# A change to a kernel

A Trainium2 kernel in raw Bass. Each change is traced through the code before it is run; then its result is given, and at the end why.

## The inputs

From the reference program:

~~~python
kernel_name = 'mk_seq_preln_d1_jaxref_r8_62a4be'
~~~

The reference program's inputs, by name, type and shape:

~~~text
L0_attn_hidden_states: float32 [8, 512, 128]
L0_attn_Wq: float32 [128, 1024]
L0_attn_Wk: float32 [128, 1024]
L0_attn_Wv: float32 [128, 1024]
L0_attn_Wo: float32 [1024, 128]
L0_attn_rel_bias: float32 [32, 16]
L0_ffn_keys: float32 [16, 128]
L0_ffn_w1: float32 [16, 512, 128]
L0_ffn_b1: float32 [16, 512]
L0_ffn_w2: float32 [16, 128, 512]
L0_ffn_b2: float32 [16, 128]
L0_ffn_rw: float32 [16, 128]
L0_ffn_rb: float32 [16]
~~~

## The kernel

This version passes the check below. Parts that the changes do not touch are left out, as marked.

~~~python
from contextlib import ExitStack
import concourse.bass as bass
from concourse import mybir
F32 = mybir.dt.float32
F32R = mybir.dt.float32r
BF16 = mybir.dt.bfloat16
U32 = mybir.dt.uint32
I32 = mybir.dt.int32
ALU = mybir.AluOpType
ACT = mybir.ActivationFunctionType
AX = mybir.AxisListType
P = 128
DH = 64
TC = 4
TOP = 4
# ... lines 16 to 22 stand in the diff
    LAST = NB - 1
    NCH = T // P
    H = wq.shape[1] // DH
    NPR = H // 2
    NE = rb.shape[1]
    F = experts.shape[2] * P // (P + D + 1)
    FC = F // P
    NBUCKET = rel_bias.shape[0]
    ROLL = 2 * S
    STRIP = S + (TC - 1) * P
    NEAR = 3 * P
    FAR = (STRIP - NEAR) // 2
    VW = 2 * P
    TILES = 2 * TC
    CHUNKS = NPR * TILES
    VISITS = NPR * TC
    BK = P // TC
    BC = 2
    BLK = BC * P
    REGION = T + BLK
    UN = 8
    NBLK = (T * TOP + NE * (BLK - 1)) // BLK
# ... lines 45 to 64 stand in the diff
        def sem(name):
            return ctx.enter_context(nc.semaphore(name))
        x_all = sb("x_all", [P, NCH, D])
        idn = sb("idn", [P, P])
# ... lines 69 to 73 left out
        xt = sb("xt", [P, S])
# ... lines 75 to 77 left out
        rk = sb("rk", [P, NE])
        lrow = sb("lrow", [P, NE])
# ... lines 80 to 99 stand in the diff
        idxf = sb("idxf", [P, TC, TOP])
        diff = sb("diff", [P, TC, TOP])
        ev = sb("ev", [P, TC, TOP])
        esum = sb("esum", [P, TC])
        einv = sb("einv", [P, TC])
        wt = sb("wt", [P, NCH, TOP])
        picked = sb("picked", [P, TC, TOP, NE])
        mask = sb("mask", [P, TC, NE], BF16)
        ones_bf = sb("ones_bf", [P, P], BF16)
        before_bf = sb("before_bf", [P, P], BF16)
# ... lines 110 to 113 left out
        PROBS = 2 * TC * S
        AHEAD = max(0, NE * EW - (H - 2) * STRIP)
        shared = sb("shared", [P, AHEAD + H * STRIP + PROBS])
# ... lines 117 to 148 left out
        y_dram = nc.dram_tensor("y_dram", [TOP * T, D], F32, kind="Internal").ap()
        y_rows = y_dram.rearrange("(n p k c) d -> n p k c d", p=P, k=TOP, c=TC)
        banks = [ctx.enter_context(nc.psum_tensor(f"bank{n}", [P, 512], F32)) for n in range(8)]
        ps_s, ps_t, ps_a, ps_o = banks[0:4], banks[4:6], banks[6], banks[7]
        ld_x0, ld_x1, ld_x, ld_c, ld_i, ld_w = sem("ld_x0"), sem("ld_x1"), sem("ld_x"), sem("ld_c"), sem("ld_i"), [sem(f"ld_w{n}") for n in "kqv"]
        ld_wo, roll_st, ld_strip = sem("ld_wo"), sem("roll_st"), [sem(f"ld_strip{g}") for g in range(H // TC)]
        ld_r, one_rdy, bf_rdy = sem("ld_r"), sem("one_rdy"), sem("bf_rdy")
# ... lines 156 to 165 left out
        t_rdy, pt_cp = sem("t_rdy"), sem("pt_cp")
        tr_rdy, pt_wr, pt_rd = sem("tr_rdy"), [sem(f"pt_wr{v}") for v in range(2)], [sem(f"pt_rd{v}") for v in range(2)]
        c_rdy, c_cp, o_rdy, res_rdy = (sem(n) for n in ("c_rdy", "c_cp", "o_rdy", "res_rdy"))
        k2_rdy, kk_rdy, rk_rdy, lc_rdy = sem("k2_rdy"), sem("kk_rdy"), sem("rk_rdy"), sem("lc_rdy")
        st2, mv2, ve2, rstd2, xn2 = (sem(n) for n in ("st2", "mv2", "ve2", "rstd2", "xn2"))
        xt2_rdy, xcp_rdy, l_rdy, lg_rdy, top_rdy, idx_rdy = (sem(n) for n in (
            "xt2_rdy", "xcp_rdy", "l_rdy", "lg_rdy", "top_rdy", "idx_rdy"))
        diff_rdy, idxf_rdy, ev_rdy, es_rdy, ei_rdy, wt_rdy = (sem(n) for n in (
            "diff_rdy", "idxf_rdy", "ev_rdy", "es_rdy", "ei_rdy", "wt_rdy"))
# ... lines 175 to 181 stand in the diff
        w1_hi = sb("w1_hi", [P, 2, F], F32R)
        w1_lo = sb("w1_lo", [P, 2, F], F32R)
        xb = sb("xb", [P, UN, BC, D + 1])
        home = sb("home", [P, UN, BC], I32)
        act_h = sb("act_h", [P, 2, FC, BLK])
        yb = sb("yb", [P, UN, BC, D])
# ... lines 188 to 212 stand in the diff
        hh_rdy, gelu_rdy = sem("hh_rdy"), sem("gelu_rdy")
# ... lines 214 to 220 stand in the diff
            return strips[:, first:end, a * (FAR + NEAR):a * (FAR + NEAR) + FAR]
        def far_bias(a, first, end):
            return far_sb[:, a, first:end].unsqueeze(2).broadcast_to([P, end - first, FAR])
# ... lines 224 to 229 left out
        def route_bank(n):
            return ps_a if n == LAST else ps_t[1]
# ... lines 232 to 268 left out
        SCATTERS = TC * TOP
# ... lines 270 to 317 left out
        def route_dve(dve, n, stage_no):
# ... lines 319 to 358 left out
            elif stage_no == 12:
                dve.wait_ge(ei_rdy, n + 1)
                dve.tensor_tensor(wt[:, bass.ds(n * TC, TC), :], ev[:], einv[:].unsqueeze(2).broadcast_to([P, TC, TOP]),
                                  ALU.mult).then_inc(wt_rdy, 1)
# ... lines 363 to 372 stand in the diff
            elif stage_no == 15:
                dve.wait_ge(sel_rdy, n + 1)
                dve.tensor_reduce(slotf[:], picked[:], AX.X, ALU.add).then_inc(slotf_rdy, 1)
            else:
                dve.wait_ge(slotf_rdy, n + 1)
# ... lines 378 to 418 stand in the diff
        ROUTE_PE_MID = {3: 1, 4: 2}
# ... lines 420 to 431 left out
        def starts(m, lag):
            return not isinstance(m, int) or m >= lag
# ... lines 434 to 440 stand in the diff
            def load(it):
                load_at(eng, regs, table, it)
            for j in range(made, UN):
                step(j, j)
            for it in range(1, PEEL // UN):
                keep()
# ... lines 447 to 453 stand in the diff
                    keep()
# ... lines 455 to 460 stand in the diff
                step(REST * UN + j, j)
            drain()
        TAIL_PE = {6: 0, 7: 1, 9: 2}
# ... lines 464 to 473 stand in the diff
            sp.dma_start(x_all[:, 0:TC, :], x[0:S].rearrange("(n p) d -> p n d", p=P)).then_inc(ld_x0, 16)
            sp.dma_start(onehot_sb, onehot.rearrange("n (a m) -> n a m", a=2)).then_inc(ld_c, 16)
            sp.dma_start(rb_sb[:], rel_bias).then_inc(ld_c, 16)
            sp.dma_start(idn[:], ident).then_inc(ld_i, 16)
# ... lines 478 to 486 left out
            def load_expert(e):
                sp.dma_start(params[:, e * EW:e * EW + B2], experts[e]).then_inc(ld_ex, 16)
                sp.dma_start(params[:, e * EW + B2:(e + 1) * EW], b2[e:e + 1, :].broadcast_to([P, D])).then_inc(ld_ex, 16)
# ... lines 490 to 499 stand in the diff
                load_strips(g)
# ... lines 501 to 520 left out
            def load_table():
                sp.wait_ge(c_rdy, NB * NPR)
                sp.dma_start(pad_sb[:], pad).then_inc(ld_pad, 16)
# ... lines 524 to 531 stand in the diff
                sp.wait_ge(pad_rdy, 1)
                for e in range(NE):
                    if e % 4 == 0:
                        sp.load(ends_at, pad_at[0:1, e:e + 4])
                    end = sp.snap(ends_at[e % 4], min_val=0, max_val=NE * REGION - BLK)
                    sp.dma_start(xs_dram[bass.ds(end, BLK), :].rearrange("(p c) d -> p (c d)", c=BC), pad_sb[:])\
                        .then_inc(pads_sent, 16)
            def block_rows(m, j):
# ... lines 540 to 543 left out
                if not isinstance(m, int) or m >= UN:
                    sp.wait_ge(xbt_rdy, m - UN + 1)
# ... lines 546 to 551 stand in the diff
                for parity in range(2):
                    sp.wait_ge(sent[parity], NB * SENT)
                sp.wait_ge(pads_sent, NE * 16)
            def first_rows():
                sp.wait_ge(k_rdy, NB * NPR)
# ... lines 557 to 562 left out
            def step(b, i):
                turn_weights(b, i)
                n = b * NPR + i + 1
                if 2 <= n < NB:
                    sp.dma_start(x_all[:, n * TC:(n + 1) * TC, :],
                                 x[n * S:(n + 1) * S].rearrange("(n p) d -> p n d", p=P)).then_inc(ld_x, 16)
                if b == LAST:
                    sp.wait_ge(neg_rdy, LAST * CHUNKS + (i + 1) * TILES)
                for _ in range(2 if b == LAST else 1 if b == 1 else 0):
                    if loaded[0] < NE and (loaded[0] + 1) * EW <= free_to(b, i):
                        load_expert(loaded[0])
# ... lines 574 to 598 stand in the diff
            def rsqrt(n):
# ... lines 600 to 608 left out
            def step(b, i):
                for v in range(TC):
                    normalise_probs(b, i, v)
                    if b == 0 and i < NPR // 2:
                        a, h = v % 2, H // 2 + 2 * i + v // 2
                        pool.tensor_copy(far_strips(a, h, h + 1), far_bias(a, h, h + 1)).then_inc(far_late, 1)
                    if (i, v) == (0, 3) and b < LAST:
                        rsqrt(b + 1)
                    for n, q in scatters_at(b, i, v):
                        route_pool(pool, n, q)
                    if exists(b - 1):
                        for stage_no in ROUTE_POOL.get((i, v), ()):
                            route_pool(pool, b - 1, stage_no)
# ... lines 622 to 628 left out
            def block_out(m, j):
# ... lines 630 to 632 left out
                for c in range(BC):
                    pool.indirect_dma_start(y_dram, bass.IndirectOffsetOnAxis(ap=home[:, j, c:c + 1], axis=0), yb[:, j, c, :],
                                            None, bounds_check=last_row, oob_is_err=False).then_inc(y_sent[j], 16)
                if isinstance(m, int):
# ... lines 637 to 649 stand in the diff
                act.wait_ge(xt_rdy, n + 1)
                act.activation(xnt_hi[:], ps_t[1][:], ACT.Copy).then_inc(xhi_rdy, 1)
            def keys_hi(b, i, bank):
# ... lines 653 to 696 left out
            def step(b, i):
                one, two, up = before(b, i, 1), before(b, i, 2), pair_after(b, i, 1)
                if exists(two[0]):
                    context(*two)
                if i == NPR - 1 and b < LAST:
                    tokens_hi(b + 1)
                exps(b, i, 0, 0)
                exps(b, i, 0, 1)
                if exists(one[0]):
                    weights_t(*one, 2, 0)
                if (b, i) == (0, 0):
                    values(0, 0, ps_t[1])
                if goes_on(up[0]):
                    values(*up, ps_a)
                if exists(one[0]):
                    weights_t(*one, 2, 1)
                    weights_t(*one, 3, 0)
                if goes_on(up[0]):
                    queries_hi(*up, ps_a)
                if exists(one[0]):
                    weights_t(*one, 3, 1)
                if goes_on(up[0]):
                    keys_hi(*up, ps_t[0])
                exps(b, i, 1, 0)
                if i in ROUTE_ACT and exists(b - 1):
                    route_act(act, b - 1, ROUTE_ACT[i])
                exps(b, i, 1, 1)
                if (b, i) == (LAST, NPR - 1):
                    act.wait_ge(at_rdy, 2)
                    load_at(act, at, par_at, 0)
                exps(b, i, 2, 0)
                exps(b, i, 2, 1)
                exps(b, i, 3, 0)
                if (b, i) == (LAST, NPR - 1):
                    act.wait_ge(ld_ex, LD_EX)
                    expert_hi(0, 0)
                    turned_hi(0, 0)
                exps(b, i, 3, 1)
# ... lines 735 to 769 left out
            queries_hi(0, 0, ps_o)
            weights_hi(1, OTHERS)
# ... lines 772 to 783 stand in the diff
                dve.wait_ge(xhi_rdy, n + 1)
                dve.tensor_tensor(xnt_lo[:], ps_t[1][:], xnt_hi[:].bitcast(F32), ALU.subtract).then_inc(xlo_rdy, 1)
            def keys_lo(b, i, bank):
# ... lines 787 to 836 left out
            def extras(b, i):
# ... lines 838 to 852 left out
                        tokens_lo(b + 1)
# ... lines 854 to 859 stand in the diff
                    dve.wait_ge(ld_x1, 16)
# ... lines 861 to 864 left out
                if exists(b - 1):
                    if i == 1:
# ... lines 867 to 924 stand in the diff
                dve.tensor_tensor(xbt_lo[:, q % 2, :], ps_xt[:, 0:BLK], xbt_hi[:, q % 2, :].bitcast(F32),
                                  ALU.subtract).then_inc(xblo_rdy, 1)
# ... lines 927 to 942 left out
            def block_dve(m, j):
                turned_lo(m, j)
                expert_lo(m, j)
# ... lines 946 to 958 stand in the diff
                scores(b, i, 0, 1)
                extras(b, i)
                reciprocal(b, i, 0)
                scores(b, i, 1, 0)
                scores(b, i, 1, 1)
                turn_blocks(b, i, 0)
                if goes_on(up[0]):
                    queries_lo(*up, ps_a)
                    keys_lo(*up, ps_t[0])
                scores(b, i, 2, 0)
                reciprocal(b, i, 1)
                scores(b, i, 2, 1)
                scores(b, i, 3, 0)
                turn_blocks(b, i, 1)
                scores(b, i, 3, 1)
                reciprocal(b, i, 2)
                late_extras(b, i)
                if (b, i) == (LAST, NPR - 1):
                    turned_lo(0, 0)
                reciprocal(b, i, 3)
# ... lines 979 to 1002 left out
            keys_lo(0, 0, ps_s[2])
# ... lines 1004 to 1019 stand in the diff
                pe.wait_ge(xn_rdy, (n + 1) * TC)
                for c in range(TC):
                    mm = pe.transpose(ps_t[1][:, c * P:(c + 1) * P], xn[:, c, :], idn[:])
                mm.then_inc(xt_rdy, 1)
# ... lines 1024 to 1087 left out
            def project_out(b, i):
# ... lines 1089 to 1091 left out
                for c in range(TC):
                    mm = pe.matmul(ps_o[:, c * D:(c + 1) * D], ctxt[:, c * P:(c + 1) * P], wo_sb[:, i, :],
# ... lines 1094 to 1100 left out
            def aside_mid(b, i):
                if (b, i) == (0, 1):
# ... lines 1103 to 1105 left out
                    pe.matmul(ps_t[1][:, 0:NE], ones[:], keys2[:], start=True, stop=True).then_inc(kk_rdy, 1)
                if i in ROUTE_PE_MID and exists(b - 1):
                    pe.wait_ge(pt_cp, 4 * (b * NPR + i))
                    route_pe(pe, b - 1, ROUTE_PE_MID[i])
# ... lines 1110 to 1115 stand in the diff
                    pe.wait_ge(bf_rdy, 1)
                    pe.wait_ge(lc_rdy, 1)
                if i in ROUTE_PE_MID and exists(b - 1):
                    if ROUTE_PE_MID[i] == 1:
# ... lines 1120 to 1125 stand in the diff
                if not isinstance(m, int) or m >= 1:
                    pe.wait_ge(xblo_rdy, m)
                pe.wait_ge(ld_xb[j], 16 * (m // UN + 1) if isinstance(m, int) else (m - j) * (16 // UN) + 16)
                for c in range(BC):
                    mm = pe.transpose(ps_xt[:, c * P:(c + 1) * P], xb[:, j, c, 0:D], idn[:])
                mm.then_inc(xbt_rdy, 1)
            def hidden(m, q):
# ... lines 1133 to 1137 left out
                for f in range(FC):
                    to, units = hidden_bank(q, f), slice(f * P, (f + 1) * P)
                    pe.matmul(to, w1_lo[:, q % 2, units], hi, start=True, stop=False)
                    pe.matmul(to, w1_hi[:, q % 2, units], lo, start=False, stop=False)
                    mm = pe.matmul(to, w1_hi[:, q % 2, units], hi, start=False, stop=True)
                    if f % BCH == BCH - 1:
                        mm.then_inc(hh_rdy, 1)
            def second(m, q):
# ... lines 1146 to 1149 left out
                for c in range(BC):
                    for f in range(FC):
                        mm = pe.matmul(ps_y[:, c * D:(c + 1) * D], act_h[:, q % 2, f, c * P:(c + 1) * P],
                                       params[:, bass.ds(w + (W2 + f * D), D)], start=(f == 0), stop=(f == FC - 1))
                mm.then_inc(y_mm, 1)
            def block_pe(m, j):
                turn(m, j)
                if isinstance(m, int) and m in TAIL_PE:
# ... lines 1158 to 1163 stand in the diff
                    second(m - LAG, j - LAG)
            def blocks_end():
                hidden(NBLK - 1, END - 1)
                second(NBLK - 2, END - 2)
                second(NBLK - 1, END - 1)
            def step(b, i):
# ... lines 1170 to 1237 left out
            for a, m in ((0, 0), (1, ROLL // 2 - 1)):
                mm = pe.matmul(ps_t[0][:, a * H:(a + 1) * H], onehot_sb[:, a, m:m + 1].broadcast_to([NBUCKET, P]), rb_sb[:],
# ... lines 1240 to 1247 left out
            project_q(0, ps_o)
            pe.wait_ge(roll_cp, 2)
            pe.wait_ge(far_cp, 1)
# ... lines 1251 to 1257 stand in the diff
    import concourse.bacc as bacc
    from concourse.bass_utils import run_bass_kernel_spmd
    a = {k: np.asarray(v) for k, v in inputs.items()}
    hs = a["L0_attn_hidden_states"]
    B, S, D = hs.shape
    NBUCKET, H = a["L0_attn_rel_bias"].shape
    E, F, _ = a["L0_ffn_w1"].shape
# ... lines 1265 to 1267 left out
    exact = half // 2
# ... lines 1269 to 1272 left out
    onehot = (np.arange(NBUCKET)[:, None] == bucket[None, :]).astype(f32)
    batch, chunk = np.divmod(np.arange(B * S // 128), 4)
    home_row = (((batch[:, None] * 128 + np.arange(128)[:, None, None]) * 4 + np.arange(4)) * 4 + chunk[:, None])
# ... lines 1276 to 1291 stand in the diff
        "b2": a["L0_ffn_b2"],
        "keys_t": a["L0_ffn_keys"].T, "rw_t": a["L0_ffn_rw"].T,
        "rb": a["L0_ffn_rb"].reshape(1, E),
# ... lines 1295 to 1303 left out
~~~

## The check

Each version is built for the chip and then run in the instruction-level simulator with its race detector on. The run must end, and the outputs must be finite and agree with the reference within bounds. A version can fail by a data race, a semaphore race, a deadlock, NaN or inf, wrong values, a read of memory that it has not written, or a refusal by the build. The simulator fills memory that was never written with NaN and refuses most reads of bytes that still belong to an earlier tile. The race detector takes semaphore waits and drains, with what follows from them, as order. Queue order serves between TensorE's matmuls and transposes, except in the row-tile case below; on another engine it does not order a compute instruction's write after an earlier compute instruction's read, whatever the distance. It also counts as data races, when nothing orders them, two engines on one PSUM bank and 32-partition quadrant, reads included; two matmuls from different row tiles of one tiling mode into one bank and quadrant; and two Pool instructions in which different Q7 cores both read or both write the same 16 partitions, the cores being counted from each operand's start partition. A wait on an engine's compute instruction covers its earlier compute instructions. Most reads of SBUF or PSUM bytes last written under another tensor's name are refused, padding included.

## Change 1, to the kernel above

~~~diff
--- before.py
+++ after.py
@@ -16,7 +16,7 @@
 EPS = 1e-5
 BIG = 3.0e38
 def layer_kernel(nc, x, wq, wk, wv, wo, rel_bias, onehot, ident, expert_no, before_tok, region, home_row, pad,
-                 block_no, upto, seg_row, par_step, experts, b2, keys_t, rw_t, rb, out):
+                 block_no, segs, experts, b2, keys_t, rw_t, rb, out):
     T, D = x.shape
     S = TC * P
     NB = T // S
@@ -45,20 +45,23 @@
     NTAB = -(-NBLK // UN) * UN
     REST = (NBLK - 1) // UN
     END = NBLK - REST * UN
-    NSEG = 2 * NE
     EARLY = 4 * UN
-    assert EARLY <= ((T - 2 * S) * TOP - NE * (BLK - 1)) // BLK
+    FULL = NB - 2
+    assert EARLY <= (FULL * S * TOP - NE * (BLK - 1)) // BLK
+    NLATE = NTAB - EARLY
     PEEL = 3 * UN
     LEAD = 4
     LAG = 2
     BCH = 512 // BLK
     W2, B1, B2 = F, 2 * F, 2 * F + FC
     EW = B2 + D
-    CH_D = TC // 2
-    SUM_D, SUM_P = TOP * CH_D, TOP
-    YB = 4
+    SUMS = TOP * TC
+    YB = 2
+    JOIN = NBLK - (NB - 2) * TOP
     LD_EX = NE * 2 * 16
-    LD_R = 10 * 16
+    LD_R = 9 * 16
+    SLOT, SHIFT = REGION // BLK, BLK.bit_length() - 1
+    assert REGION % BLK == 0
     with ExitStack() as ctx:
         def sb(name, shape, dt=F32, stack=ctx):
             return stack.enter_context(nc.sbuf_tensor(name, shape, dt))
@@ -80,20 +83,20 @@
         lconst = sb("lconst", [P, NE])
         ones = sb("ones", [P, P])
         eno = sb("eno", [P, NE])
-        region_sb = sb("region_sb", [P, NE])
-        carry = sb("carry", [P, NE])
+        hist = sb("hist", [P, NB + 1, NE])
+        segs_sb = sb("segs_sb", [P, 5])
         home_sb = sb("home_sb", [P, NCH, TOP])
-        blkno_sb = sb("blkno_sb", [1, NTAB])
-        upto_sb = sb("upto_sb", [1, NE, NE])
+        blkno_sb = sb("blkno_sb", [P, NLATE])
         par_at = sb("par_at", [1, NTAB], I32)
         row_at = sb("row_at", [1, NTAB], I32)
-        nblk = sb("nblk", [1, NSEG])
-        nblk_i = sb("nblk_i", [1, NE], I32)
-        fill = sb("fill", [1, NE], I32)
-        ends16 = sb("ends16", [1, NE])
-        jump16 = sb("jump16", [1, NE])
-        eob = sb("eob", [1, EARLY])
-        hops16 = sb("hops16", [1, EARLY])
+        fill = sb("fill", [P, 3], I32)
+        level = sb("level", [P, 3])
+        count = sb("count", [P, 1], BF16)
+        start = sb("start", [P, 1])
+        first, ends, base = sb("first", [P, 1]), sb("ends", [P, 1]), sb("base", [P, 1])
+        done = sb("done", [P, 2])
+        within = sb("within", [P, NLATE])
+        row_of = sb("row_of", [P, NLATE])
         lg = sb("lg", [P, TC, NE])
         top = sb("top", [P, TC, 8])
         idx = sb("idx", [P, TC, 8], U32)
@@ -175,7 +178,8 @@
         pick_rdy, mask_rdy, rank_rdy, free_rdy, carry_rdy, sel_rdy, slotf_rdy, slot_rdy = (sem(n) for n in (
             "pick_rdy", "mask_rdy", "rank_rdy", "free_rdy", "carry_rdy", "sel_rdy", "slotf_rdy", "slot_rdy"))
         copy_rdy, sent = sem("copy_rdy"), [sem("sent_even"), sem("sent_odd")]
-        ld_ex, tab, at_rdy = sem("ld_ex"), sem("tab"), sem("at_rdy")
+        ld_ex, at_rdy, no_done, caps_rdy = sem("ld_ex"), sem("at_rdy"), sem("no_done"), sem("caps_rdy")
+        plan_mm, planned = [sem(f"plan_mm{a}") for a in range(2)], [sem(f"planned{a}") for a in range(2)]
         attn.close()
         xbt_hi = sb("xbt_hi", [P, 2, BLK], F32R)
         xbt_lo = sb("xbt_lo", [P, 2, BLK], F32R)
@@ -188,25 +192,12 @@
         warm = sb("warm", [P, TC])
         pad_sb = sb("pad_sb", [P, BC * (D + 1)])
         pad_at = sb("pad_at", [1, NE], I32)
-        upto_all = sb("upto_all", [1, NSEG, NSEG])
-        seg_sb = sb("seg_sb", [1, NSEG + 1])
-        step_sb = sb("step_sb", [1, NSEG])
-        nall = sb("nall", [1, NE])
-        cum = sb("cum", [1, NSEG, NSEG])
-        ends = sb("ends", [1, NSEG])
-        gap = sb("gap", [1, NSEG])
-        jump = sb("jump", [1, NSEG])
-        past = sb("past", [1, NTAB - EARLY, NSEG])
-        steps = sb("steps", [1, NTAB - EARLY, NSEG])
-        stepf = sb("stepf", [1, NTAB - EARLY])
-        hops = sb("hops", [1, NTAB - EARLY])
-        rowf = sb("rowf", [1, NTAB - EARLY])
-        yk = shared[:, 0:YB * TOP * S].rearrange("p (a k c d) -> p a k c d", k=TOP, c=TC, d=D)
+        yk = shared[:, NE * EW:NE * EW + YB * TOP * S].rearrange("p (a k c d) -> p a k c d", k=TOP, c=TC, d=D)
         ps_xt, ps_y, ps_h = banks[0], banks[1], (banks[2:4], banks[4:6])
         def hidden_bank(q, f):
             return ps_h[q % 2][f // BCH][:, f % BCH * BLK:(f % BCH + 1) * BLK]
         ld_pad = sem("ld_pad")
-        ld_tab, tab2, pad_rdy, pads_sent = (sem(n) for n in ("ld_tab", "tab2", "pad_rdy", "pads_sent"))
+        pad_rdy, pads_sent = sem("pad_rdy"), sem("pads_sent")
         ld_xb = [sem(f"ld_xb{j}") for j in range(UN)]
         xbt_rdy, xbhi_rdy, xblo_rdy, w1hi_rdy, w1lo_rdy = (sem(n) for n in (
             "xbt_rdy", "xbhi_rdy", "xblo_rdy", "w1hi_rdy", "w1lo_rdy"))
@@ -214,7 +205,7 @@
         y_mm, home_rdy, yb_rdy = sem("y_mm"), sem("home_rdy"), sem("yb_rdy")
         y_sent = [sem(f"y_sent{j}") for j in range(UN)]
         ld_y = [[sem(f"ld_y{a}_{k}") for k in range(TOP)] for a in range(YB)]
-        weighed, sum_d, sum_p = sem("weighed"), sem("sum_d"), sem("sum_p")
+        summed = sem("summed")
         st_out = sem("st_out")
         FIRST, OTHERS = slice(0, VW), slice(VW, H * DH)
         def far_strips(a, first, end):
@@ -363,10 +354,11 @@
             elif stage_no == 13:
                 dve.wait_ge(rank_rdy, n + 1)
                 dve.tensor_tensor(free[:], route_bank(n)[:, 0:TC * NE].rearrange("p (c e) -> p c e", e=NE),
-                                  carry[:].unsqueeze(1).broadcast_to([P, TC, NE]), ALU.add).then_inc(free_rdy, 1)
+                                  hist[:, n:n + 1, :].broadcast_to([P, TC, NE]), ALU.add).then_inc(free_rdy, 1)
             elif stage_no == 14:
                 dve.wait_ge(free_rdy, n + 1)
-                dve.tensor_tensor(carry[:], route_bank(n)[:, TC * NE:(TC + 1) * NE], carry[:], ALU.add).then_inc(carry_rdy, 1)
+                dve.tensor_tensor(hist[:, n + 1, :], route_bank(n)[:, TC * NE:(TC + 1) * NE], hist[:, n, :], ALU.add)\
+                    .then_inc(carry_rdy, 1)
                 dve.wait_ge(pick_rdy, n + 1)
                 dve.tensor_tensor(picked[:], picked[:], free[:].unsqueeze(2).broadcast_to([P, TC, TOP, NE]),
                                   ALU.mult).then_inc(sel_rdy, 1)
@@ -378,41 +370,84 @@
                 dve.tensor_copy(slot[:], slotf[:].rearrange("p c k -> p (c k)")).then_inc(slot_rdy, 1)
                 dve.wait_ge(carry_rdy, n + 1)
         ROUTE_STAGES = 17
-        def early_table(dve, stage_no):
-            cum = picked[0:1].rearrange("p c k e -> p (c k e)")[:, 0:NE * NE].rearrange("p (a b) -> p a b", a=NE)
-            past = xt[0:1, 0:EARLY * NE].rearrange("p (n e) -> p n e", e=NE)
+        caps = picked[:].rearrange("p c k e -> p (c k e)")[:, 0:FULL * NE]
+        def plan_of(part):
+            groups, blocks = (FULL, slice(0, EARLY)) if part == 0 else (NB, slice(EARLY, NBLK))
+            return groups, groups * NE, blocks, blocks.stop - blocks.start, 0 if part else 1
+        def plan_pe(pe, part, bank, stage_no):
+            groups, q, blocks, nb, cap = plan_of(part)
             if stage_no == 0:
-                dve.scalar_tensor_tensor(fill[:], carry[0:1, :], 0.0, region_sb[0:1, :], ALU.add, ALU.subtract)\
-                    .then_inc(tab, 1)
-                dve.wait_ge(tab, 1)
-                dve.tensor_scalar(nblk_i[:], fill[:], BLK.bit_length() - 1, None, ALU.logical_shift_right).then_inc(tab, 1)
-                dve.wait_ge(tab, 2)
-                dve.tensor_copy(nblk[:, 0:NE], nblk_i[:]).then_inc(tab, 1)
+                pe.wait_ge(carry_rdy, groups)
+                if cap:
+                    pe.wait_ge(caps_rdy, 1)
+                for a in range(2):
+                    mm = pe.matmul(bank[0:q, a:a + 1], hist[:, 1 - a:1 - a + groups, :].rearrange("p g e -> p (g e)"),
+                                   idn[:, 0:1], start=True, stop=True)
+                if cap:
+                    mm = pe.matmul(bank[0:q, 2:3], caps, idn[:, 0:1], start=True, stop=True)
+                mm.then_inc(plan_mm[part], 1)
             elif stage_no == 1:
-                dve.wait_ge(tab, 3)
-                dve.tensor_tensor(cum, upto_sb[:], nblk[:, 0:NE].unsqueeze(1).broadcast_to([1, NE, NE]), ALU.mult)\
-                    .then_inc(tab, 1)
-                dve.tensor_scalar(jump16[:], nblk[:, 0:NE], float(-BLK), float(REGION), ALU.mult, ALU.add).then_inc(tab, 1)
-                dve.wait_ge(tab, 5)
-                dve.tensor_reduce(ends16[:], cum, AX.X, ALU.add).then_inc(tab, 1)
+                pe.wait_ge(planned[part], 5)
+                pe.matmul(bank[0:q, 3:4], before_bf[0:q, 0:q], count[0:q, :], start=True, stop=True).then_inc(plan_mm[part], 1)
+            else:
+                pe.wait_ge(planned[part], 12)
+                pe.matmul(bank[0:1, 64:64 + nb], segs_sb[0:q, 4:5], within[0:q, 0:nb], start=True, stop=True)
+                pe.matmul(bank[0:1, 128:128 + nb], ones[0:q, 0:1], row_of[0:q, 0:nb], start=True, stop=True)\
+                    .then_inc(plan_mm[part], 1)
+        def plan_dve(dve, part, bank, stage_no):
+            groups, q, blocks, nb, cap = plan_of(part)
+            now = planned[part]
+            if stage_no == "caps":
+                dve.wait_ge(carry_rdy, groups)
+                dve.tensor_copy(caps.rearrange("p (g e) -> p g e", e=NE), hist[:, groups:groups + 1, :].broadcast_to([P, groups, NE]))\
+                    .then_inc(caps_rdy, 1)
+            elif stage_no == 0:
+                dve.wait_ge(plan_mm[part], 1)
+                dve.scalar_tensor_tensor(fill[0:q, 0:2 + cap], bank[0:q, 0:2 + cap], 0.0, segs_sb[0:q, 0:2 + cap], ALU.add, ALU.add)\
+                    .then_inc(now, 1)
+                dve.wait_ge(now, 1)
+                dve.tensor_scalar(fill[0:q, 0:2 + cap], fill[0:q, 0:2 + cap], SHIFT, None, ALU.logical_shift_right).then_inc(now, 1)
+                dve.wait_ge(now, 2)
+                dve.tensor_copy(level[0:q, 0:2 + cap], fill[0:q, 0:2 + cap]).then_inc(now, 1)
+            elif stage_no == 1:
+                dve.wait_ge(now, 3)
+                if cap:
+                    dve.tensor_scalar(level[0:q, 0:2], level[0:q, 0:2], level[0:q, 2:3], None, ALU.min).then_inc(now, 1)
+                else:
+                    dve.tensor_tensor(level[:, 1:2], level[:, 1:2], done[:, 0:1], ALU.subtract).then_inc(now, 1)
+                dve.wait_ge(now, 4)
+                with nc.allow_low_precision(reason="small whole numbers, exact"):
+                    dve.tensor_tensor(count[0:q, :], level[0:q, 0:1], level[0:q, 1:2], ALU.subtract).then_inc(now, 1)
+                dve.tensor_tensor(start[0:q, :], level[0:q, 1:2], segs_sb[0:q, 3:4], ALU.add).then_inc(now, 1)
             elif stage_no == 2:
-                dve.wait_ge(tab, 6)
-                dve.tensor_tensor(past, blkno_sb[:, 0:EARLY].unsqueeze(2).broadcast_to([1, EARLY, NE]),
-                                  ends16[:].unsqueeze(1).broadcast_to([1, EARLY, NE]), ALU.is_ge).then_inc(tab, 1)
+                dve.wait_ge(plan_mm[part], 2)
+                dve.tensor_copy(first[0:q, :], bank[0:q, 3:4]).then_inc(now, 1)
+                dve.tensor_tensor(ends[0:q, :], bank[0:q, 3:4], count[0:q, :], ALU.add).then_inc(now, 1)
+                dve.wait_ge(now, 6)
+                dve.tensor_tensor(base[0:q, :], start[0:q, :], bank[0:q, 3:4], ALU.subtract).then_inc(now, 1)
             elif stage_no == 3:
-                dve.wait_ge(tab, 7)
-                dve.tensor_reduce(eob[:], past, AX.X, ALU.add).then_inc(tab, 1)
+                dve.wait_ge(now, 9)
+                dve.tensor_scalar(within[0:q, 0:nb], blkno_sb[0:q, 0:nb], first[0:q, :], None, ALU.is_ge).then_inc(now, 1)
+                dve.wait_ge(now, 10)
+                dve.scalar_tensor_tensor(within[0:q, 0:nb], blkno_sb[0:q, 0:nb], ends[0:q, :], within[0:q, 0:nb],
+                                         ALU.is_lt, ALU.mult).then_inc(now, 1)
+                dve.wait_ge(now, 11)
+                dve.scalar_tensor_tensor(row_of[0:q, 0:nb], blkno_sb[0:q, 0:nb], base[0:q, :], within[0:q, 0:nb],
+                                         ALU.add, ALU.mult).then_inc(now, 1)
             elif stage_no == 4:
-                dve.wait_ge(tab, 8)
-                dve.tensor_scalar(par_at[:, 0:EARLY], eob[:], float(NE - 1), float(EW), ALU.min, ALU.mult).then_inc(at_rdy, 1)
-                dve.tensor_tensor(past, past, jump16[:].unsqueeze(1).broadcast_to([1, EARLY, NE]), ALU.mult).then_inc(tab, 1)
+                dve.wait_ge(plan_mm[part], 3)
+                dve.tensor_copy(par_at[:, blocks], bank[0:1, 64:64 + nb]).then_inc(at_rdy, 1)
+                dve.tensor_scalar(row_at[:, blocks], bank[0:1, 128:128 + nb], float(BLK), float(NE * REGION), ALU.mult, ALU.add)\
+                    .then_inc(at_rdy, 1)
             else:
-                dve.wait_ge(tab, 9)
-                dve.tensor_reduce(hops16[:], past, AX.X, ALU.add).then_inc(tab, 1)
-                dve.wait_ge(tab, 10)
-                dve.scalar_tensor_tensor(row_at[:, 0:EARLY], blkno_sb[:, 0:EARLY], float(BLK), hops16[:], ALU.mult, ALU.add)\
-                    .then_inc(at_rdy, 1)
-        EARLY_TABLE = {0: (0, 1), 1: (2, 3), 2: (4, 5)}
+                dve.wait_ge(no_done, 1)
+                dve.tensor_scalar(done[0:q, 1:2], ends[0:q, :], float(EARLY), None, ALU.min).then_inc(now, 1)
+                dve.wait_ge(now, 13)
+                dve.scalar_tensor_tensor(done[0:q, 0:1], first[0:q, :], float(EARLY), done[0:q, 1:2], ALU.min, ALU.subtract)\
+                    .then_inc(now, 1)
+        PLAN_DVE = {(LAST, 0): (1,), (LAST, 1): (3,)}
+        PLAN_DVE_LATE = {(LAST - 1, NPR - 2): ("caps",), (LAST - 1, NPR - 1): (0,), (LAST, 0): (2,), (LAST, 1): (4,), (LAST, 2): (5,)}
+        PLAN_PE = {(LAST - 1, NPR - 1): 0, (LAST, 0): 1, (LAST, 1): 2}
         ROUTE_DVE = {2: (0, 1, 2), 3: (3,), 4: (7, 8, 9), 5: (15, 16)}
         ROUTE_DVE_LATE = {3: (4, 5, 6), 4: (13, 14), 5: (10, 11, 12)}
         ROUTE_PE = {3: 0}
@@ -434,7 +469,7 @@
         def load_at(eng, regs, table, it):
             for q in range(0, UN if regs else 0, 4):
                 eng.load(regs[LAG + q:LAG + q + 4], table[0:1, bass.ds(it * UN + q, 4)])
-        def run_blocks(eng, step, drain, made, regs=None, table=None, rest=None):
+        def run_blocks(eng, step, drain, made, regs=None, table=None, rest=None, looped=REST):
             def keep():
                 for j in range(LAG if regs else 0):
                     eng.reg_mov(regs[j], regs[UN + j])
@@ -447,7 +482,7 @@
                 load(it)
                 for j in range(UN):
                     step(it * UN + j, j)
-            for first, end in ((PEEL // UN, EARLY // UN), (EARLY // UN, REST)):
+            for first, end in ((PEEL // UN, EARLY // UN), (EARLY // UN, looped)):
                 if first == EARLY // UN and rest:
                     rest()
                 with eng.Fori(first, end) as it:
@@ -455,6 +490,11 @@
                     load(it)
                     for j in range(UN):
                         step(it * UN + j, j)
+            for it in range(looped, REST):
+                keep()
+                load(it)
+                for j in range(UN):
+                    step(it * UN + j, j)
             keep()
             load(REST)
             for j in range(END):
@@ -464,10 +504,19 @@
         TAIL_ACT = {6: 0, 8: 1}
         TAIL_DVE = {5: (3,), 7: (4, 5, 6), 8: (7, 8, 9), 9: (10, 11, 13, 14), 10: (12, 15, 16)}
         TAIL_POOL = {1: ("rstd",), 3: ("copy",)}
-        TAIL_POOL.update({8 + q: (q,) for q in range(SCATTERS)})
-        TAIL_TABLE = {11 + n: n for n in range(8)}
-        PADS = 17
+        TAIL_POOL.update({8 + q: (2 * q, 2 * q + 1) for q in range(6)})
+        TAIL_POOL.update({14 + q: (12 + q,) for q in range(4)})
+        TAIL_PLAN_PE = {11: 0, 14: 1, 17: 2}
+        TAIL_PLAN_DVE = {12: 0, 13: 1, 15: 2, 16: 3, 18: 4}
+        PADS = 20
+        def complete(n):
+            return min(NBLK, max(EARLY + NE, (S * TOP * (n + 1) + NE * (BLK - 1)) // BLK))
         assert max(TAIL_POOL) < PEEL
+        FETCH_FROM = JOIN + 3
+        FETCH = {FETCH_FROM: range(YB)}
+        STORE = {JOIN + (n + 1) * TOP + UN: n for n in range(NB) if JOIN + (n + 1) * TOP + UN < NBLK}
+        LATE_STORES = len(STORE)
+        assert all(JOIN + n * TOP >= complete(n) + 6 for n in range(NB - 2))
         block = ctx.enter_context(nc.Block())
         @block.sync
         def _(sp):
@@ -490,10 +539,10 @@
             load_strips(0)
             sp.dma_start(x_all[:, TC:2 * TC, :], x[S:2 * S].rearrange("(n p) d -> p n d", p=P)).then_inc(ld_x1, 16)
             for to, src in ((keys_sb, keys_t), (rw_sb, rw_t), (lrow, rb.broadcast_to([P, NE])), (eno, expert_no), (before_sb, before_tok),
-                            (region_sb, region), (carry, region), (home_sb, home_row.rearrange("p (n k) -> p n k", k=TOP)),
-                            (blkno_sb, block_no),
-                            (upto_sb, upto.rearrange("o (a b) -> o a b", a=NSEG)[:, 0:NE, 0:NE])):
+                            (home_sb, home_row.rearrange("p (n k) -> p n k", k=TOP)),
+                            (blkno_sb, block_no.broadcast_to([P, NLATE])), (segs_sb, segs)):
                 sp.dma_start(to[:], src).then_inc(ld_r, 16)
+            sp.dma_start(hist[:, 0, :], region).then_inc(ld_r, 16)
             load_strips(1)
             sp.dma_start(wo_sb[:], wo.rearrange("(n p) d -> p n d", p=P)).then_inc(ld_wo, 16)
             for g in range(2, H // TC):
@@ -524,8 +573,6 @@
                 sp.wait_ge(ld_pad, 16)
                 sp.dma_start(xs_dram[NE * REGION:NE * REGION + BLK, :].rearrange("(p c) d -> p (c d)", c=BC), pad_sb[:])\
                     .then_inc(ld_pad, 16)
-                for to, src in ((upto_all, upto.rearrange("o (a b) -> o a b", a=NSEG)), (seg_sb, seg_row), (step_sb, par_step)):
-                    sp.dma_start(to[:], src).then_inc(ld_tab, 16)
             ends_at = [sp.alloc_register(f"end{e}") for e in range(4)]
             rows = [sp.alloc_register(f"row{j}") for j in range(LAG + UN)]
             def fill_up():
@@ -546,6 +593,24 @@
                     sp.wait_ge(home_rdy, m - UN + 1)
                 row = sp.snap(rows[LAG + j], min_val=0, max_val=NE * REGION)
                 sp.dma_start(xb[:, j], xs_dram[bass.ds(row, BLK), :].rearrange("(p c) d -> p c d", c=BC)).then_inc(ld_xb[j], 16)
+                if isinstance(m, int):
+                    if m in FETCH:
+                        for n in FETCH[m]:
+                            fetch(n)
+                    if m in STORE:
+                        store(STORE[m])
+                        fetch(STORE[m] + YB)
+            def fetch(n):
+                if n >= YB:
+                    sp.wait_ge(summed, (n - YB + 1) * SUMS)
+                for j in range(UN):
+                    sp.wait_ge(y_sent[j], BC * 16 * -(-(complete(n) - j) // UN))
+                for k in range(TOP):
+                    sp.dma_start(yk[:, n % YB, k], y_rows[n, :, k]).then_inc(ld_y[n % YB][k], 16)
+            def store(n):
+                sp.wait_ge(summed, (n + 1) * SUMS)
+                sp.dma_start(out[n * S:(n + 1) * S, :].rearrange("(n p) d -> p n d", p=P),
+                             x_all[:, n * TC:(n + 1) * TC, :]).then_inc(st_out, 16)
             def rest():
                 sp.wait_ge(at_rdy, 4)
                 sp.wait_ge(ld_pad, 32)
@@ -574,25 +639,16 @@
                         loaded[0] += 1
             run_steps(step, lambda: None)
             assert loaded[0] == NE
-            run_blocks(sp, block_rows, lambda: None, LEAD - 1, rows, row_at, rest)
-            for j in range(UN):
-                sp.wait_ge(y_sent[j], BC * 16 * (REST + (1 if j < END else 0)))
-            def fetch(n):
-                for k in range(TOP):
-                    sp.dma_start(yk[:, n % YB, k], y_rows[n, :, k]).then_inc(ld_y[n % YB][k], 16)
-            for n in range(YB):
-                fetch(n)
-            for n in range(NB):
-                sp.wait_ge(sum_d, (n + 1) * SUM_D)
-                sp.wait_ge(sum_p, (n + 1) * SUM_P)
-                sp.dma_start(out[n * S:(n + 1) * S, :].rearrange("(n p) d -> p n d", p=P),
-                             x_all[:, n * TC:(n + 1) * TC, :]).then_inc(st_out, 16)
+            run_blocks(sp, block_rows, lambda: None, LEAD - 1, rows, row_at, rest, looped=FETCH_FROM // UN)
+            for n in range(LATE_STORES, NB):
+                store(n)
                 if n + YB < NB:
                     fetch(n + YB)
             sp.wait_ge(st_out, 16 * NB)
         @block.gpsimd
         def _(pool):
             pool.memset(minus_half[:], -0.5).then_inc(half_rdy, 1)
+            pool.memset(done[:], 0.0).then_inc(no_done, 1)
             pool.memset(ones[:], 1.0).then_inc(one_rdy, 1)
             pool.memset(ones_bf[:], 1.0).then_inc(one_rdy, 1)
             pool.wait_ge(half_rdy, 1)
@@ -637,13 +693,6 @@
                     for q in TAIL_POOL.get(m, ()):
                         route_pool(pool, LAST, q)
             run_blocks(pool, block_out, lambda: None, 0)
-            for n in range(NB):
-                here = x_all[:, n * TC + CH_D:(n + 1) * TC, :]
-                for k in range(TOP):
-                    pool.wait_ge(weighed, (n * TOP + k + 1) * (TC - CH_D))
-                    if k:
-                        pool.wait_ge(sum_p, n * SUM_P + k)
-                    pool.tensor_tensor(here, here, yk[:, n % YB, k, CH_D:TC, :], ALU.add).then_inc(sum_p, 1)
         @block.scalar
         def _(act):
             def tokens_hi(n):
@@ -772,12 +821,6 @@
             weights_hi(2, OTHERS)
             run_steps(step, drain)
             run_blocks(act, block_act, blocks_end, LEAD, at, par_at, lambda: act.wait_ge(at_rdy, 4))
-            for n in range(NB):
-                for k in range(TOP):
-                    act.wait_ge(ld_y[n % YB][k], 16 * (n // YB + 1))
-                    for c in range(CH_D, TC):
-                        rows = yk[:, n % YB, k, c, :]
-                        act.activation(rows, rows, ACT.Copy, scale=wt[:, n * TC + c, k:k + 1]).then_inc(weighed, 1)
         @block.vector
         def _(dve):
             def tokens_lo(n):
@@ -854,6 +897,8 @@
                 if exists(b - 1):
                     for stage_no in ROUTE_DVE.get(i, ()):
                         route_dve(dve, b - 1, stage_no)
+                for stage_no in PLAN_DVE.get((b, i), ()):
+                    plan_dve(dve, 0, ps_t[1], stage_no)
             def late_extras(b, i):
                 if (b, i) == (0, 0):
                     routing_constants(0)
@@ -867,58 +912,16 @@
                         residual(b - 1)
                     for stage_no in ROUTE_DVE_LATE.get(i, ()):
                         route_dve(dve, b - 1, stage_no)
-                if b == LAST:
-                    for stage_no in EARLY_TABLE.get(i, ()):
-                        early_table(dve, stage_no)
-            def table(stage_no):
-                new = slice(NE, NSEG)
-                if stage_no == 0:
-                    dve.tensor_copy(pad_at[:], carry[0:1, :]).then_inc(pad_rdy, 1)
-                    dve.scalar_tensor_tensor(fill[:], carry[0:1, :], float(BLK - 1), region_sb[0:1, :], ALU.add, ALU.subtract)\
-                        .then_inc(tab2, 1)
-                    dve.wait_ge(tab2, 1)
-                    dve.tensor_scalar(nblk_i[:], fill[:], BLK.bit_length() - 1, None, ALU.logical_shift_right).then_inc(tab2, 1)
-                    dve.wait_ge(tab2, 2)
-                    dve.tensor_copy(nall[:], nblk_i[:]).then_inc(tab2, 1)
-                    dve.wait_ge(tab2, 3)
-                    dve.tensor_tensor(nblk[:, new], nall[:], nblk[:, 0:NE], ALU.subtract).then_inc(tab2, 1)
-                elif stage_no == 1:
-                    dve.wait_ge(ld_tab, 16 * 3)
-                    dve.scalar_tensor_tensor(seg_sb[:, new], nblk[:, 0:NE], float(BLK), seg_sb[:, new], ALU.mult, ALU.add)\
-                        .then_inc(tab2, 1)
-                    dve.wait_ge(tab2, 5)
-                    dve.tensor_tensor(gap[:], seg_sb[:, 1:NSEG + 1], seg_sb[:, 0:NSEG], ALU.subtract).then_inc(tab2, 1)
-                    dve.wait_ge(tab2, 6)
-                    dve.scalar_tensor_tensor(jump[:], nblk[:], float(-BLK), gap[:], ALU.mult, ALU.add).then_inc(tab2, 1)
-                    dve.tensor_tensor(cum[:], upto_all[:], nblk[:].unsqueeze(1).broadcast_to([1, NSEG, NSEG]), ALU.mult)\
-                        .then_inc(tab2, 1)
-                elif stage_no == 2:
-                    dve.wait_ge(tab2, 8)
-                    dve.tensor_reduce(ends[:], cum[:], AX.X, ALU.add).then_inc(tab2, 1)
-                elif stage_no == 3:
-                    dve.wait_ge(tab2, 9)
-                    dve.tensor_tensor(past[:], blkno_sb[:, EARLY:NTAB].unsqueeze(2).broadcast_to([1, NTAB - EARLY, NSEG]),
-                                      ends[:].unsqueeze(1).broadcast_to([1, NTAB - EARLY, NSEG]), ALU.is_ge).then_inc(tab2, 1)
-                elif stage_no == 4:
-                    dve.wait_ge(tab2, 10)
-                    dve.tensor_tensor(steps[:], past[:], step_sb[:].unsqueeze(1).broadcast_to([1, NTAB - EARLY, NSEG]), ALU.mult)\
-                        .then_inc(tab2, 1)
-                elif stage_no == 5:
-                    dve.wait_ge(tab2, 11)
-                    dve.tensor_reduce(stepf[:], steps[:], AX.X, ALU.add).then_inc(tab2, 1)
-                elif stage_no == 6:
-                    dve.tensor_tensor(past[:], past[:], jump[:].unsqueeze(1).broadcast_to([1, NTAB - EARLY, NSEG]), ALU.mult)\
-                        .then_inc(tab2, 1)
-                    dve.wait_ge(tab2, 12)
-                    dve.tensor_copy(par_at[:, EARLY:NTAB], stepf[:]).then_inc(at_rdy, 1)
-                else:
-                    dve.wait_ge(tab2, 13)
-                    dve.tensor_reduce(hops[:], past[:], AX.X, ALU.add).then_inc(tab2, 1)
-                    dve.wait_ge(tab2, 14)
-                    dve.scalar_tensor_tensor(rowf[:], blkno_sb[:, EARLY:NTAB], float(BLK), hops[:], ALU.mult, ALU.add)\
-                        .then_inc(tab2, 1)
-                    dve.wait_ge(tab2, 15)
-                    dve.tensor_scalar(row_at[:, EARLY:NTAB], rowf[:], float(NE * REGION), None, ALU.min).then_inc(at_rdy, 1)
+                for stage_no in PLAN_DVE_LATE.get((b, i), ()):
+                    plan_dve(dve, 0, ps_t[1], stage_no)
+            def combine(n, k):
+                dve.wait_ge(ld_y[n % YB][k], 16 * (n // YB + 1))
+                for c in range(TC):
+                    if k:
+                        dve.wait_ge(summed, n * SUMS + (k - 1) * TC + c + 1)
+                    here = x_all[:, n * TC + c, :]
+                    dve.scalar_tensor_tensor(here, yk[:, n % YB, k, c, :], wt[:, n * TC + c, k:k + 1], here,
+                                             ALU.mult, ALU.add).then_inc(summed, 1)
             at = [dve.alloc_register(f"v_at{j}") for j in range(LAG + UN)]
             def turned_lo(m, q):
                 dve.wait_ge(xbhi_rdy, m + 1)
@@ -946,13 +949,21 @@
                 if isinstance(m, int):
                     for stage_no in TAIL_DVE.get(m, ()):
                         route_dve(dve, LAST, stage_no)
-                    if m in TAIL_TABLE:
-                        table(TAIL_TABLE[m])
+                    if m == min(TAIL_PLAN_DVE) - 1:
+                        dve.wait_ge(carry_rdy, NB)
+                        dve.tensor_copy(pad_at[:], hist[0:1, NB, :]).then_inc(pad_rdy, 1)
+                    if m in TAIL_PLAN_DVE:
+                        plan_dve(dve, 1, ps_o, TAIL_PLAN_DVE[m])
+                    if m >= JOIN:
+                        combine(*divmod(m - JOIN, TOP))
                 if starts(m, LAG):
                     finish(m - LAG, j - LAG)
             def blocks_end():
                 finish(NBLK - 2, END - 2)
                 finish(NBLK - 1, END - 1)
+                for n in range(NB - 2, NB):
+                    for k in range(TOP):
+                        combine(n, k)
             def step(b, i):
                 up = pair_after(b, i, 1)
                 scores(b, i, 0, 0)
@@ -1004,16 +1015,7 @@
             queries_lo(0, 0, ps_o)
             dve.wait_ge(far_rdy, 2)
             run_steps(step, drain)
-            run_blocks(dve, block_dve, blocks_end, LEAD, at, par_at, lambda: dve.wait_ge(at_rdy, 4))
-            for n in range(NB):
-                for k in range(TOP):
-                    dve.wait_ge(ld_y[n % YB][k], 16 * (n // YB + 1))
-                    for c in range(CH_D):
-                        if k:
-                            dve.wait_ge(sum_d, n * SUM_D + (k - 1) * CH_D + c + 1)
-                        here = x_all[:, n * TC + c, :]
-                        dve.scalar_tensor_tensor(here, yk[:, n % YB, k, c, :], wt[:, n * TC + c, k:k + 1], here,
-                                                 ALU.mult, ALU.add).then_inc(sum_d, 1)
+            run_blocks(dve, block_dve, blocks_end, LEAD, at, par_at, lambda: dve.wait_ge(at_rdy, 4), looped=JOIN // UN)
         @block.tensor
         def _(pe):
             def tokens_t(n):
@@ -1110,6 +1112,9 @@
                 if i == 6 and b < LAST:
                     pe.wait_ge(pt_cp, 4 * (b * NPR + i))
                     tokens_t(b + 1)
+                if (b, i) in PLAN_PE:
+                    pe.wait_ge(pt_cp, 4 * (b * NPR + i))
+                    plan_pe(pe, 0, ps_t[1], PLAN_PE[b, i])
             def aside_taken(b, i):
                 if (b, i) == (0, 1):
                     pe.wait_ge(rk_rdy, 1)
@@ -1120,6 +1125,11 @@
                         pe.wait_ge(lg_rdy, b)
                     else:
                         pe.wait_ge(carry_rdy, b)
+                if (b, i) in PLAN_PE:
+                    if PLAN_PE[b, i] == 2:
+                        pe.wait_ge(at_rdy, 2)
+                    else:
+                        pe.wait_ge(planned[0], (1, 9)[PLAN_PE[b, i]])
             at = [pe.alloc_register(f"p_at{j}") for j in range(LAG + UN)]
             def turn(m, q):
                 j = q % UN
@@ -1158,6 +1168,10 @@
                     if TAIL_PE[m] == 2:
                         pe.wait_ge(lg_rdy, NB)
                     route_pe(pe, LAST, TAIL_PE[m])
+                if isinstance(m, int) and m in TAIL_PLAN_PE:
+                    if TAIL_PLAN_PE[m] == 0:
+                        pe.wait_ge(res_rdy, NB)
+                    plan_pe(pe, 1, ps_o, TAIL_PLAN_PE[m])
                 if starts(m, 1):
                     hidden(m - 1, j - 1)
                 if starts(m, LAG):
@@ -1251,7 +1265,7 @@
             run_steps(step, drain)
             run_blocks(pe, block_pe, blocks_end, LEAD, at, par_at, lambda: pe.wait_ge(at_rdy, 4))
 _INS = ["x", "wq", "wk", "wv", "wo", "rel_bias", "onehot", "ident", "expert_no", "before_tok", "region", "home_row", "pad",
-         "block_no", "upto", "seg_row", "par_step", "experts", "b2", "keys_t", "rw_t", "rb"]
+         "block_no", "segs", "experts", "b2", "keys_t", "rw_t", "rb"]
 def kernel(**inputs):
     import math
     import numpy as np
@@ -1276,16 +1290,18 @@
     home_row = home_row.astype(f32).reshape(128, -1)
     pad = np.zeros((128, 2, D + 1), f32)
     pad[:, :, D] = 4 * B * S
+    expert = np.arange(128) % E
+    region = expert * (B * S + 256)
+    segs = np.stack([255 - region, 255 - region, -region, (expert - E) * (B * S // 256 + 1),
+                     expert * (F * 2 * D // 128 + F // 128 + D)], axis=1).astype(f32)
     arrays = {
         "x": hs.reshape(B * S, D),
         "wq": a["L0_attn_Wq"], "wk": a["L0_attn_Wk"], "wv": a["L0_attn_Wv"], "wo": a["L0_attn_Wo"],
         "rel_bias": a["L0_attn_rel_bias"], "onehot": onehot, "ident": np.eye(128, dtype=f32),
         "expert_no": np.tile(np.arange(E, dtype=f32), (128, 1)),
         "before_tok": np.triu(np.ones((128, 128), f32), 1), "region": np.tile(np.arange(E, dtype=f32) * (B * S + 256), (128, 1)),
-        "home_row": home_row, "pad": pad.reshape(128, -1), "block_no": np.arange(B * S * 4 // 256 + E, dtype=f32)[None],
-        "upto": np.tril(np.ones((2 * E, 2 * E), f32)).reshape(1, -1),
-        "seg_row": np.append(np.tile(np.arange(E, dtype=f32), 2), f32(E))[None] * (B * S + 256),
-        "par_step": np.tile(np.append(np.ones(E - 1, f32), f32(1 - E)), 2)[None] * (F * 2 * D // 128 + F // 128 + D),
+        "home_row": home_row, "pad": pad.reshape(128, -1), "block_no": np.arange(-(-(B * S * 4 + E * 255) // 2048) * 8 - 32, dtype=f32)[None],
+        "segs": segs,
         "experts": np.concatenate([a["L0_ffn_w1"].transpose(0, 2, 1),
                                    a["L0_ffn_w2"].reshape(E, D, F // 128, 128).transpose(0, 3, 2, 1).reshape(E, 128, -1),
                                    a["L0_ffn_b1"].reshape(E, F // 128, 128).transpose(0, 2, 1)], axis=2),
~~~

### Trace

1. The diff, hunk by hunk.
- Signature: `segs` replaces `upto, seg_row, par_step`.
- Constants: `FULL`, `NLATE`, `SUMS`, `YB = 2`, `JOIN`, `LD_R = 9 * 16`, `SLOT`, `SHIFT`.
- SBUF: `hist` replaces `carry`; `segs_sb`, `level`, `count`, `within`, `row_of`, `done` are new; `blkno_sb` is [P, NLATE].
- Semaphores: `no_done`, `caps_rdy`, `plan_mm`, `planned`, `summed`; the table ones go. `yk` moves above `NE * EW`.
- Routing stages 13 and 14 use `hist`. `plan_pe`/`plan_dve` replace the tables, on `ps_t[1]` and then `ps_o`.
- `run_blocks` gains `looped`; tail dictionaries, `fetch` and `store` change.
- Pool and Activation lose the weighing; Vector gains `combine`. The host builds `segs` and a shorter `block_no`.

2. Sizes. `S = 512`, `BLK = 256`, `TOP = 4`. `level[:, 1:2]` in part 1 needs q = 128, and the names `jump16` and `ends16` suggest NE = 16, so NB = 8 and T = 4096. The assert gives (6*2048 - 4080)//256 = 32 = EARLY, which agrees. NBLK = (16384 + 4080)//256 = 79, NTAB = 80, REST = 78//8 = 9, END = 7, NLATE = 48. Host `block_no`: ceil(20464/2048)*8 - 32 = 48, which fits. `LD_R`: eight transfers in the loop plus `hist` make nine. SBUF names shrink by about 900 bytes per partition, so space is not a question.

3. Does the plan compute the right blocks? `bank[0:q, a]` takes row 0 of `hist` through `idn[:, 0:1]`: column 0 after the batch, column 1 before. `segs` adds 255 - region, the shift gives ceilings, and part 0 caps by the floor in column 2. `before_bf` gives the exclusive prefix. Row: (level1 + (e-16)*17 + n - first)*256 + 16*4352, with SLOT = 17 on both sides. Part 1 subtracts `done` = min(first,32) - min(ends,32), the negative of the blocks taken, so it starts after them. The values agree.

4. Semaphore counts of part 0. Vector stage 0 gives `planned` 1, 2, 3; stage 1 gives 4, 5, 6; stage 2 gives 7, 8, 9; stage 3 gives 10, 11, 12; stage 5 gives 13, 14. TensorE waits 5 before reading `count` and 12 before `within`; `aside_taken` waits 1, 9 and `at_rdy` 2, each after the last Vector read of that bank. Part 1 uses the non-cap branch, which also increments once, so counts 4 to 6 match. `done` partitions 96 to 127 come from the Pool memset, covered by `dve.wait_ge(no_done, 1)`; its DVE write is covered by the later waits on `planned[1]`. The first use of `ps_t[1]`, at (6, 7), follows the pt_cp wait.

5. `caps` lives in `picked`. Is it overwritten early? It is written at (6, 6) after stage 16 waited `slotf_rdy`, read by TensorE at (6, 7), and Vector waits `plan_mm` there; `picked` is rewritten in step 7. Closed by `dve.wait_ge(plan_mm[part], 1)`.

6. Operands: `fill` is int32 before the shift, `count` is BF16 holding at most a few blocks under `allow_low_precision`, and each Vector instruction has at most one PSUM tensor input. Later `start=True` matmuls in the bank clear bits, not data, as the Trainium skill's PSUM page states; none of these groups accumulates. Legal.

7. Tail plan. `carry_rdy` reaches 8 at Vector m = 9; `pad_at` is copied at 11; TensorE stages at 11, 14, 17 alternate with Vector 12, 13, 15, 16, 18. Vector at m = 16 needs only `second(14)`, issued at TensorE m = 16, before its m = 17 wait. `rest` at block 32 waits `at_rdy` 4, reached at 18. No cycle.

8. Fetch and combine. JOIN = 55. Synchronisation m = 58 fetches batches 0 and 1, with `complete` = 48 blocks sent. Vector waits at m = 55; the loader at 58 needs block 50 finished, and `finish(52)` is already done. Middle: Vector waits for batch 2 at m = 63; the loader's store at 67 needs block 59 and `summed` 16, both reached. Batch 3: 67 against 71, needing block 63, past `finish(64)`. Last: after block 78 stores 3 and 4 release fetches 5 and 6; fetch 7 needs `summed` 96, reached at m = 78, and all 79 blocks, sent once Vector's final `finish` calls run. No deadlock.

9. Does `complete(n)` bound the blocks? If early blocks go beyond batch n, at most 16 partial ones remain, so 48; otherwise the ceilings' sum, so 55 and 63 for n = 4 and 5. The reuse of `yk` is closed by `sp.wait_ge(summed, (n - YB + 1) * SUMS)`. `yk` takes 4096 floats, no more than PROBS, above NE*EW.

10. Are the address tables fully written? The old code wrote `par_at[:, EARLY:NTAB]` and `row_at[:, EARLY:NTAB]`, elements 32 to 79. The new one writes `par_at[:, blocks]` and `row_at[:, blocks]` with `slice(EARLY, NBLK)`, elements 32 to 78, nb = 47. Part 0 covers 0 to 31. Element 79 has no printed writer.

11. Does anything read element 79? After the loop, `load(REST)` calls `load_at` with it = 9. For q = 4 it executes `eng.load(regs[LAG + q:LAG + q + 4], table[0:1, bass.ds(it * UN + q, 4)])`, which covers 76, 77, 78, 79. Only `END` = 7 steps follow, so the register from 79 is never used in an address, but the load still reads four bytes that nothing wrote. It occurs on the synchronisation engine for `row_at` and on Activation, Vector and TensorE for `par_at`. NBLK = 8*NB + NE - 1 is 7 modulo 8 for NE = 8 or 16, so the gap does not depend on the exact size guess. `blkno_sb`, `within` and `row_of` are all NLATE = 48 wide, so the forty-eighth column exists and is left out only by the slice.

12. Weighing. The new accesses with the most exposure, `yk` refill and `done`, close. Steps 10 and 11 leave a read of unwritten table bytes on every schedule. The value is unused, so wrong values would not follow; the remaining doubt is whether an integer register load of such bytes is refused. The forecast is a read of never-written memory at the last table load.

Verdict before the run: it reads memory that it has not written, or goes out of bounds (chance of passing: 38 in 100).

### Result

The version read memory that it had not written, or went out of bounds.

~~~text
RuntimeError: Attempt to read data for sbuf tensor row_at (id: 27) accessed memory that's partially uninitialized
~~~

## Trying a fix

Steps 10 and 11 already found this fault. The message's `row_at` (id 27) is the table that the synchronisation engine loads; "partially uninitialized" fits elements 76 to 79 with only 79 unwritten. Ending the slice at `NTAB` fills it, in `par_at` too.

~~~diff
--- before.py
+++ after.py
@@ -373,5 +373,5 @@
         caps = picked[:].rearrange("p c k e -> p (c k e)")[:, 0:FULL * NE]
         def plan_of(part):
-            groups, blocks = (FULL, slice(0, EARLY)) if part == 0 else (NB, slice(EARLY, NBLK))
+            groups, blocks = (FULL, slice(0, EARLY)) if part == 0 else (NB, slice(EARLY, NTAB))
             return groups, groups * NE, blocks, blocks.stop - blocks.start, 0 if part else 1
         def plan_pe(pe, part, bank, stage_no):
~~~

Part 1 now computes 48 columns, the width of `blkno_sb`, `within` and `row_of`, and writes elements 32 to 79 of both tables. In the bank, columns 64 to 111 and 128 to 175 stay apart. No count changes, and block 79 is never run. The remaining risk is a later fault, in the fetches or sums that overlap the last blocks, which the stopped run could not reach. Chance of passing: 82 in 100.

The patched version passed the check.

The pass confirms that filling both tables to element 79 closes the refusal; the patched version was not run on a chip. The patch cures the fault and gives up nothing of the change. One shared slice mends `row_at` and `par_at` together, so neither was tested alone. "could not reach" is too wide: the sync code issues the fetches at m = 58, 67 and 71 before `load(REST)`.

## Why change 1 failed

The deciding rule is the check's on reads of unwritten memory: a register load of such bytes fails, even when its value is unused. Before the change, the removed code wrote `EARLY:NTAB`, so the padding element held a value. After the patch, a block number past the last `ends` gets offset 0 and the pad row `NE * REGION`. A chip would likely have been unharmed (not run), since the printed code never uses that register.

The trace in hindsight. The forecast was right. Step 1 is loose on the sums: Activation lost the weighing and Pool the adding of half the chunks, while Vector already weighed and added the other half. Step 11 decided it, once step 10 had set the written range against the old one. Step 2's "about 900 bytes" counts only the first group of SBUF names; the table names removed after `attn.close()`, such as `upto_all` and `past`, come on top, so its conclusion on space stands. Step 12 left open "whether an integer register load of such bytes is refused"; the run settles that it is for `row_at`, while no run shows the same refusal for `par_at`. Step 10's lack of a "printed writer" rested partly on left-out lines, and the message bears it out for `row_at`. The sizes in step 2 were inferred from names such as `ends16`; with NE = 16 they agree with the printed assert. Step 7's "needs only" is too narrow: at m = 16 Vector's `turned_lo` also waits for `xbhi_rdy` to reach 17, and Activation's part of that chain is left out; TensorE's `turn(16)` also comes before its wait at m = 17. Step 5's reuse of `picked` and step 7's absence of a cycle also lean on left-out routing lines; the pass of the patched version supports both in the simulator.

To carry over. When a change rewrites how a lookup table is filled, compare the written range with the width of the grouped loads that read it, including the final partial group whose surplus elements are never used.
